# A change to a kernel

A Trainium2 kernel in raw Bass for eight cores. Each change is traced through the code before it is run; then its result is given, and at the end why.

## The inputs

The reference program's inputs, by name, type and shape, before any split over the cores:

~~~text
L0_attn_x: float32 [8, 2048, 1024]
L0_attn_ln_g: float32 [1024]
L0_attn_ln_b: float32 [1024]
L0_attn_Wx: float32 [1024, 1024]
L0_attn_Ww: float32 [1024, 1024]
L0_attn_bw: float32 [1024]
L0_attn_Wk: float32 [1024, 1024]
L0_attn_Wv: float32 [1024, 1024]
L0_attn_Wr: float32 [1024, 1024]
L0_attn_Wo: float32 [1024, 1024]
L0_ffn_ln_gamma: float32 [1024]
L0_ffn_ln_beta: float32 [1024]
L0_ffn_fc1_q: int32 [1024, 4096]
L0_ffn_fc1_scales: float32 [8, 4096]
L0_ffn_fc1_bias: float32 [4096]
L0_ffn_fc2_q: int32 [4096, 1024]
L0_ffn_fc2_scales: float32 [32, 1024]
L0_ffn_fc2_bias: float32 [1024]
~~~

## The kernel

This version passes the check below. Parts that the changes do not touch are left out, as marked.

~~~python
import itertools
import numpy as np
import ml_dtypes
from contextlib import ExitStack
import concourse.bass as bass
import concourse.mybir as mybir
from concourse.bass_utils import run_bass_kernel_spmd
F32 = mybir.dt.float32
F16 = mybir.dt.float16
BF16 = mybir.dt.bfloat16
I32 = mybir.dt.int32
AF = mybir.ActivationFunctionType
ALU = mybir.AluOpType
D = 1024
NH = 16
L = 128
W = 32
NSUB = 4
EPS = 1e-5
KSL = 8
T = 2048
NCH = T // L
K1_C = 64
R_C = 192
DEL_C = 320
EPS_C = 321
ES_C = 322
NE = 324
EST = 324
def build_constants():
    ind = np.triu(np.ones((L, L), np.float32))
    U = np.zeros((L, NE), np.float32)
# ... lines 33 to 43 left out
PRE = [("K", i) for i in range(8)] + [("Z", i) for i in range(2)] + [("R", i) for i in range(2)]
def slot_fill(s):
# ... lines 46 to 49 left out
    blks = [("V", 2 * s), ("V", 2 * s + 1)]
    if 0 < s and s + 1 < NCH:
        blks += [("Z", 2 * s + 2), ("Z", 2 * s + 3)]
    if s == 1:
        blks += [("R", 6), ("R", 7)]
    if 1 < s and p < NCH // 2:
        blks += [("K" if s % 2 == 0 else "R", 4 * p + j) for j in range(4)]
    return [blks[i:i + 1] for i in range(8)]
FILL = [slot_fill(s) for s in range(NCH)]
NF = 4
for _i in range(NF):
    FILL[NCH - 1][3 + _i] = [("F", _i)]
LEAD = [[("O", 2 * s - 2), ("O", 2 * s - 1)] if s else [("R", 2)] for s in range(NCH)]
ORDER = list(PRE)
for _s in range(NCH):
    ORDER += LEAD[_s]
    ORDER += [blk for pt in FILL[_s] for blk in pt]
ORDER += [("O", 2 * NCH - 2), ("O", 2 * NCH - 1)]
BLK_N = {blk: n for n, blk in enumerate(ORDER)}
NPB = 4
NW0 = 27
NDQ = 48
NQ2E = NDQ - 32
XT = [[s + 4] if s + 4 < NCH else [] for s in range(NCH)]
DQ_T = list(range(16, 48)) + list(range(16))
NST = 32
DQ_N = [0, 2, 2] + [3] * 8 + [2, 2, 6, 5, 5]
DQ = [list(range(sum(DQ_N[:s]), sum(DQ_N[:s + 1]))) for s in range(NCH)]
def build():
    nc = bass.Bass("TRN2", target_bir_lowering=False,
                   dynamic_dma_scratch_size=2048)
    ctx = ExitStack()
    def din(name, shape, dt=F32):
        return nc.dram_tensor(name, shape, dt, kind="ExternalInput").ap()
    x = din("x", [T, D])
    cols = din("cols", [128, 128])
    bw = din("bw", [D])
    WxT, Ww = din("WxT", [D, D]), din("Ww", [D, D])
    Wk, Wv, Wr, Wo = (din(n, [D, D]) for n in ("Wk", "Wv", "Wr", "Wo"))
    q1, s1 = din("q1", [D, 4096], I32), din("s1", [8, 4096])
    q2, s2, b2f = din("q2", [4096, D], I32), din("s2", [32, D]), din("b2f", [D])
    c_U = din("c_U", [L, NE], F16)
    c_MSK = din("c_MSK", [L, 128], BF16)
    out = nc.dram_tensor("out", [T, D], F32, kind="ExternalOutput").ap()
    def dram(name, shape, dt):
        return nc.dram_tensor(name, shape, dt, kind="Internal").ap()
    u_d = dram("u_d", [T, D], F32)
    xn2_d = dram("xn2_d", [T, D], BF16)
    w1_d = dram("w1_d", [128, 32 * D], BF16)
    w2_d = dram("w2_d", [128, 32 * D], BF16)
    s1b_d = dram("s1b_d", [8, 4096], BF16)
    s2b_d = dram("s2b_d", [32, D], BF16)
    ARENA = (nc.sbuf_bytes_remaining - 64) & ~31
    arena = nc.alloc_sbuf_tensor("arena", [128, ARENA], mybir.dt.uint8)
    abase = nc.lookup_mloc(arena).addr
    at = [abase]
    def sb(name, shape, dt):
        o = at[0]
        at[0] = (o + int(np.prod(shape[1:])) * mybir.dt.size(dt) + 31) & ~31
        assert at[0] <= abase + ARENA, (name, at[0] - abase)
        return nc.alloc_sbuf_tensor_at(name, shape, dt, offset=o)
    colt = sb("colt", [128, 128], F32)
# ... lines 112 to 130 left out
    sc2 = sb("sc2", [128, D], BF16)
# ... lines 132 to 145 left out
    at[0] = max(at[0], hbase + 28672)
# ... lines 147 to 159 left out
    S = [sb(f"S{i}", [128, 512], BF16) for i in range(2)]
# ... lines 161 to 167 left out
    dqi = [sb(f"dqi{i}", [128, D], I32) for i in range(3)]
    obase = at[0]
    sc1 = sb("sc1", [128, 4 * D], BF16)
    rbase = at[0]
    xr = [sb(f"xr{i}", [128, D], F32) for i in range(3)]
    xn2b = [sb(f"xn2b{i}", [128, D], BF16) for i in range(2)]
    NRA, NRB = 6, 6
    at[0] = ebase
    wsa = [sb(f"wsa{i}", [128, D], F32) for i in range(NRA)]
    assert at[0] <= eend
    at[0] = qbase
    wsb = [sb(f"wsb{i}", [128, D], F32) for i in range(3)]
    at[0] = rbase
    wsb += [sb(f"wsb{i + 3}", [128, D], F32) for i in range(3)]
    xq = [nc.alloc_sbuf_tensor_at(f"xq{i}", [128, D], F32, offset=nc.lookup_mloc(rfm[i]).addr)
          for i in range(2)]
    at[0] = wbase
    fw1 = sb("fw1", [128, 32 * D], BF16)
    assert at[0] == hbase
    fh = sb("fh", [128, 32 * 512], BF16)
    assert at[0] <= xbase
    at[0] = xbase
    fxn2 = [sb("fxn20", [128, KSL * 512], BF16)]
    assert at[0] == dbase
    fw2 = sb("fw2", [128, 32 * D], BF16)
    fu = [sb("fu0", [128, D], F32)]
    assert at[0] <= dend
    at[0] = qbase
    fxn2.append(sb("fxn21", [128, KSL * 512], BF16))
    b2h = sb("b2h", [128, D], F32)
    assert at[0] == obase
    fo = [sb(f"fo{i}", [128, D], F32) for i in range(2)]
    assert at[0] == rbase
    ft = [sb(f"ft{i}", [128, D], F32) for i in range(2)]
    fu += [sb(f"fu{i}", [128, D], F32) for i in range(1, 3)]
    at[0] = obase
    q2i = dqi + [sb(f"q2i{i}", [128, D], I32) for i in range(2)]
    NQ2 = 5
    up = nc.alloc_psum_tensor("up", [128, 1024], F32).ap()
    op = nc.alloc_psum_tensor("op", [128, 512], F32).ap()
    pb = [nc.alloc_psum_tensor(f"pb{i}", [128, 512], F32).ap() for i in range(NPB)]
    tb = nc.alloc_psum_tensor("tb", [128, 512], F32).ap()
    tbb = tb.bitcast(BF16)
    mbanks = [up[:, 0:512], up[:, 512:1024], op, tb] + pb
    f1b = [up[:, 0:512], up[:, 512:1024], op]
    def sem(name):
        return ctx.enter_context(nc.semaphore(name))
    d_c0, d_const, d_bw, d_scl = sem("d_c0"), sem("d_const"), sem("d_bw"), sem("d_scl")
    d_wa = [sem(f"d_wa{i}") for i in range(NRA)]
    d_wb = [sem(f"d_wb{i}") for i in range(NRB)]
    s_init, s_bw = sem("s_init"), sem("s_bw")
    s_ck, s_cw, s_cp = sem("s_ck"), sem("s_cw"), sem("s_cp")
    s_Mmm, s_Mev = sem("s_Mmm"), sem("s_Mev")
    d_x = [sem("d_x0"), sem("d_x1")]
    d_xq = [sem("d_xq0"), sem("d_xq1")]
    s_b1, s_v1, s_p1, s_xn, s_tx, s_xnf = (sem("s_b1"), sem("s_v1"), sem("s_p1"),
                                           sem("s_xn"), sem("s_tx"), sem("s_xnf"))
    s_mm = {kd: sem(f"s_mm{kd}") for kd in "ZKRVO"}
    s_za, s_ze, s_zl, s_sp = sem("s_za"), sem("s_ze"), sem("s_zl"), sem("s_sp")
    s_re, s_rl, s_r, s_k, s_v = sem("s_re"), sem("s_rl"), sem("s_r"), sem("s_k"), sem("s_v")
    s_Emm, s_E, s_kt, s_rt, s_r0 = (sem("s_Emm"), sem("s_E"), sem("s_kt"), sem("s_rt"),
                                    sem("s_r0"))
    s_P, s_pe, s_PV, s_y = sem("s_P"), sem("s_pe"), sem("s_PV"), sem("s_y")
    s_sa, s_Sa, s_Sd, s_S = sem("s_sa"), sem("s_Sa"), sem("s_Sd"), sem("s_S")
    d_xt, d_kh = sem("d_xt"), sem("d_kh")
    d_xr = [sem(f"d_xr{i}") for i in range(3)]
    d_u = [sem(f"d_u{i}") for i in range(3)]
    d_n = [sem("d_n0"), sem("d_n1")]
    s_b2, s_v2, s_p2, s_u, s_b3, s_v3, s_p3 = (sem("s_b2"), sem("s_v2"), sem("s_p2"), sem("s_u"),
                                               sem("s_b3"), sem("s_v3"), sem("s_p3"))
    s_x2 = sem("s_x2")
    d_dqi = [sem(f"d_dqi{i}") for i in range(3)]
    d_sc = sem("d_sc")
    d_q2 = [sem(f"d_q2{i}") for i in range(NQ2)]
    d_dqw = [sem("d_dqw0"), sem("d_dqw1")]
    s_dq = sem("s_dq")
    d_w1 = [sem(f"d_w1{i}") for i in range(4)]
    d_w2 = [sem(f"d_w2{i}") for i in range(4)]
    d_b2 = sem("d_b2")
    d_fx = [sem(f"d_fx{i}") for i in range(2)]
    d_mi = [sem(f"d_mi{j}") for j in range(3)]
    d_o = [sem("d_o0"), sem("d_o1")]
    s_b2h, s_fx, s_f1, s_silu, s_f2 = (sem("s_b2h"), sem("s_fx"), sem("s_f1"),
                                       sem("s_silu"), sem("s_f2"))
    s_xp, s_t, s_bn, s_mv, s_rs = sem("s_xp"), sem("s_t"), sem("s_bn"), sem("s_mv"), sem("s_rs")
    s_id, s_out = sem("s_id"), sem("s_out")
    s_free = {"Z": s_sp, "K": s_k, "R": s_re, "V": s_v, "O": s_u, "F": s_silu}
    s_mm["F"] = s_f1
    def tx_bank(c):
        return op.bitcast(BF16) if c in (1, 3) else tbb
    def x_home(c):
        if c in (2, 3):
            return xq[c - 2], 1, d_xq[c - 2]
        return xb[c % 2], (c // 2 if c >= 4 else 1), d_x[c % 2]
    def sync_prog(e):
        def x_load(c):
            dst, _, done = x_home(c)
            if c >= 4:
                e.wait_ge(s_xn, 1 + (c - 4) if c < 6 else c - 1)
            e.dma_start(out=dst[:, :], in_=x[L * c:L * (c + 1), :]).then_inc(done, 16)
        def wk_load(n):
            if n >= NRA:
                e.wait_ge(s_ck, n - NRA + 1)
            e.dma_start(out=wsa[n % NRA][:, :],
                        in_=Wk[128 * n:128 * (n + 1), :]).then_inc(d_wa[n % NRA], 16)
        def ww_load(n):
            h, j = n // 4, n % 4
            r = 8 + n
            if r - NRA < 8:
                e.wait_ge(s_ck, r - NRA + 1)
            else:
                e.wait_ge(s_cw, r - NRA - 7)
            e.dma_start(out=wsa[r % NRA][:, :].rearrange("q (a f) -> q a f", a=2),
                        in_=Ww[256 * j:256 * (j + 1), 512 * h:512 * (h + 1)].rearrange(
                            "(a q) f -> q a f", q=128)).then_inc(d_wa[r % NRA], 16)
        def wb_load(n):
            if n >= NRB:
                e.wait_ge(s_cp, n - NRB + 1)
            src = (WxT, Wr, Wv, Wo)[n // 8]
            e.dma_start(out=wsb[n % NRB][:, :],
                        in_=src[128 * (n % 8):128 * (n % 8 + 1), :]).then_inc(d_wb[n % NRB], 16)
# ... lines 289 to 291 left out
        for n in range(3):
            wk_load(n)
        x_load(2)
        wk_load(3)
        x_load(3)
        for n in range(4, 8):
            wk_load(n)
# ... lines 299 to 305 left out
        for n in range(4, 8):
            ww_load(n)
        for dst, src in ((cU, c_U), (msk, c_MSK)):
            e.dma_start(out=dst[:, :], in_=src).then_inc(d_const, 16)
        for n in range(8, 16):
            wb_load(n)
        x_load(4)
        for n in range(16, 24):
            wb_load(n)
        x_load(5)
        for n in range(24, 32):
            wb_load(n)
        k_transpose(e, 0)
        e.wait_ge(s_cp, 28)
        xr_load(e, 0)
        e.wait_ge(d_scl, 32)
        e.dma_start(out=sc1[:, :], in_=s1b_d.unsqueeze(1).broadcast_to(
            [8, 16, 4096])).then_inc(d_sc, 16)
        e.dma_start(out=sc2[:, :], in_=s2b_d.unsqueeze(1).broadcast_to(
            [32, 4, D])).then_inc(d_sc, 16)
        for s in range(NCH):
            for c in XT[s]:
                if s:
                    xn_transpose(e, c)
            if s == 0:
                e.wait_ge(s_cp, 32)
                for t in range(3):
                    dq_load(e, t)
            else:
                xr_load(e, s)
            if s + 6 < NCH:
                x_load(s + 6)
            if s == 14:
                e.wait_ge(s_mm["R"], 32)
                e.wait_ge(s_mm["V"], 28)
                e.wait_ge(d_n[0], 16 * 2)
                e.wait_ge(d_n[1], 16 * 2)
                fx_load(e, 0)
            if 0 < s < NCH - 1:
                k_transpose(e, s)
            for t in DQ[s][:1]:
                dq_store(e, t)
            if s >= 2:
                attn_stores(e, s - 2)
            for t in DQ[s][1:]:
                dq_store(e, t)
            if s == 15:
                e.wait_ge(s_mm["Z"], 32)
                w1_load(e, 2)
        sync_ffn(e)
    def xr_load(e, s):
        if s >= 3:
            e.wait_ge(d_u[s % 3], 16 * (s // 3))
        e.dma_start(out=xr[s % 3][:, :],
                    in_=x[L * s:L * (s + 1), :]).then_inc(d_xr[s % 3], 16)
    def xn_transpose(e, c):
        p, t0 = c // 2, 128 * (c % 2)
        e.wait_ge(s_xn, c + 1)
        if p >= 3:
            e.wait_ge(s_mm["V"], 4 * (p - 2))
        e.dma_start_transpose(out=xn_fm[p % 3][:, :, t0:t0 + 128],
                              in_=xn_tm[:, :]).then_inc(d_xt, 16)
    def k_transpose(e, c):
        e.wait_ge(s_kt, 4 * (c + 1))
        if c:
            e.wait_ge(s_sa, c)
        e.dma_start_transpose(out=khtm[:, :].rearrange("q (k f) -> q k f", k=KSL),
                              in_=kt3[:, :, :].rearrange("q k t -> q (k t)")).then_inc(d_kh, 16)
    def attn_stores(e, c):
        e.wait_ge(s_u, 2 * (c + 1))
        e.dma_start(out=u_d[L * c:L * (c + 1), :], in_=xr[c % 3][:, :]).then_inc(d_u[c % 3], 16)
        e.wait_ge(s_x2, c + 1)
        e.dma_start(out=xn2_d[L * c:L * (c + 1), :],
                    in_=xn2b[c % 2][:, :]).then_inc(d_n[c % 2], 16)
    def dq_load(e, n):
        t = DQ_T[n]
        if t < 32:
            blk, j = t // 8, t % 8
            src = q1[128 * j:128 * (j + 1), 1024 * blk:1024 * (blk + 1)]
        else:
            src = q2[128 * (t - 32):128 * (t - 31), :]
        e.dma_start(out=dqi[n % 3][:, :], in_=src).then_inc(d_dqi[n % 3], 16)
    def dq_store(e, n):
        t = DQ_T[n]
        e.wait_ge(s_dq, n + 1)
        if n < NST:
            dst = w1_d if t < 32 else w2_d
            e.dma_start(out=dst[:, D * (t % 32):D * (t % 32 + 1)],
                        in_=dqw[n % 2][:, :]).then_inc(d_dqw[n % 2], 16)
        if n + 3 < NDQ:
            dq_load(e, n + 3)
    def fx_load(e, g):
        e.dma_start_transpose(out=fxn2[g % 2][:, :].rearrange("q (k t) -> q k t", k=KSL),
                              in_=xn2_d[512 * g:512 * (g + 1), :]).then_inc(d_fx[g % 2], 16)
    def w1_load(e, b):
        for t in range(2):
            e.wait_ge(d_dqw[t], 16 * 4 * (b - 1))
        e.dma_start(out=fw1[:, 8192 * b:8192 * (b + 1)],
                    in_=w1_d[:, 8192 * b:8192 * (b + 1)]).then_inc(d_w1[b], 16)
    def q2_load(e, m):
        e.dma_start(out=q2i[m % NQ2][:, :],
                    in_=q2[128 * (NQ2E + m):128 * (NQ2E + m + 1), :]).then_inc(d_q2[m % NQ2], 16)
    def u_load(e, c):
        e.dma_start(out=fu[c % 3][:, :],
                    in_=u_d[L * c:L * (c + 1), :]).then_inc(d_mi[c % 3], 16)
    def sync_ffn(e):
        e.wait_ge(s_mm["V"], 32)
        w1_load(e, 3)
        attn_stores(e, NCH - 2)
        for m in range(NQ2):
            q2_load(e, m)
        e.wait_ge(s_sp, 32)
        e.wait_ge(s_r, 32)
        e.wait_ge(d_xt, 16 * (NCH - 5))
        e.wait_ge(s_kt, 4 * NCH)
        e.wait_ge(s_rt, 2 * NCH)
        for t in range(2):
            e.wait_ge(d_dqw[t], 16 * NST // 2)
        for b in range(4):
            e.dma_start(out=fw2[:, 4096 * b:4096 * (b + 1)],
                        in_=w2_d[:, 4096 * b:4096 * (b + 1)]).then_inc(d_w2[b], 16)
        for m in range(NQ2, 8):
            e.wait_ge(s_dq, NDQ + m - NQ2 + 1)
            q2_load(e, m)
        attn_stores(e, NCH - 1)
        for m in range(8, 32 - NQ2E):
            e.wait_ge(s_dq, NDQ + m - NQ2 + 1)
            q2_load(e, m)
        for b in range(3):
            e.wait_ge(d_u[b], 16 * (6 if b == 0 else 5))
        for b in range(2):
            e.wait_ge(d_n[b], 16 * 8)
        for c in range(3):
            u_load(e, c)
        e.wait_ge(s_dq, NDQ + 32 - NQ2E)
        e.dma_start(out=b2h[:, :], in_=b2f[None, :].broadcast_to([128, D])).then_inc(d_b2, 16)
        fx_load(e, 1)
        for g in range(4):
            if g in (1, 2):
                e.wait_ge(s_f1, 32 * g)
                fx_load(e, g + 1)
            for c in range(4 * g, 4 * g + 4):
                if c == NCH - 1:
                    break
                e.wait_ge(s_out, c + 1)
                e.dma_start(out=out[L * c:L * (c + 1), :],
                            in_=fo[c % 2][:, :]).then_inc(d_o[c % 2], 16)
                if c + 3 < NCH:
                    u_load(e, c + 3)
        for h in range(2):
            e.wait_ge(s_out, NCH + h)
            e.dma_start(out=out[L * (NCH - 1):L * NCH, 512 * h:512 * (h + 1)],
                        in_=fo[1][:, 512 * h:512 * (h + 1)]).then_inc(d_o[1], 16)
        e.wait_ge(d_o[0], 16 * 8)
        e.wait_ge(d_o[1], 16 * 9)
    def tensor_prog(e):
# ... lines 462 to 465 left out
        for k in range(KSL):
            e.wait_ge(s_ck, k + 1)
            for m in range(4):
                for q in range(2):
                    f0 = D * k + 128 * (2 * m + q)
                    ins = e.matmul(pb[m][:, 256 * q:256 * (q + 1)], wK[:, f0:f0 + 128],
                                   xn_fm[0][:, k, :], start=(k == 0 and q == 0),
                                   stop=(k == KSL - 1), skip_group_check=True)
                if k == KSL - 1:
                    ins.then_inc(s_mm["K"], 1)
            if k == 2:
                tensor_xT(e, 2)
# ... lines 478 to 494 left out
        for h in range(2):
            kb = (6, 4)[h]
            for k in range(KSL):
                if h == 0:
                    e.wait_ge(s_cp, k + 1)
                e.wait_ge(s_cw, 4 * h + k // 2 + 1)
                if k < kb:
# ... lines 502 to 512 left out
    def tensor_xT(e, c):
        e.wait_ge(s_xn, c + 1)
        if c == 4:
            e.wait_ge(s_Mev, 16)
        if c >= 2:
            e.wait_ge(s_xnf, c - 1)
        for k in range(KSL):
            ins = e.transpose(tx_bank(c)[:, 128 * k:128 * (k + 1)], xn_tm[:, 128 * k:128 * (k + 1)],
                              idn[:, :])
        ins.then_inc(s_tx, 1)
    def tensor_block(e, blk):
        kd, idx = blk
# ... lines 525 to 532 left out
        if kd == "O":
            c, h = idx // 2, idx % 2
            e.wait_ge(s_y, 2 * c + 2)
            if idx == 0:
                e.wait_ge(s_cp, 32)
            for k in range(KSL):
                ins = e.matmul(bank, yfm[c % 2][:, 128 * k:128 * (k + 1)],
                               wO[:, D * k + 512 * h:D * k + 512 * (h + 1)], start=(k == 0),
                               stop=(k == KSL - 1), skip_group_check=True)
        elif kd in "ZV":
# ... lines 543 to 547 left out
            if kd == "V" and idx == 0:
                e.wait_ge(s_cp, 24)
            xs = xn_fm[(c // 2) % 3]
            t0 = 128 * (c % 2)
# ... lines 552 to 558 left out
        else:
# ... lines 560 to 562 left out
            if kd == "R" and idx == 0:
                e.wait_ge(s_cp, 16)
            for q in range(2):
                f0 = 128 * (2 * m + q)
                for k in range(KSL):
                    ins = e.matmul(bank[:, 256 * q:256 * (q + 1)], w[:, D * k + f0:D * k + f0 + 128],
                                   xn_fm[p % 3][:, k, :], start=(k == 0), stop=(k == KSL - 1),
                                   skip_group_check=True)
        ins.then_inc(s_mm[kd], 1)
    def tensor_E(e, c, sl):
        if c == 0 and sl == 0:
            e.wait_ge(d_const, 32)
        if sl < 2:
            if c:
                e.wait_ge(s_pe, 2 * c)
        else:
            e.wait_ge(s_E, 8 * c + sl - 1)
        e.wait_ge(s_sp, 2 * c + 1 + sl // 4)
        e.matmul(up[:, 512 * (sl % 2):512 * (sl % 2) + NE], spb[c % 2][:, 128 * sl:128 * (sl + 1)],
                 cU[:, :], start=True, stop=True, skip_group_check=True).then_inc(s_Emm, 1)
# ... lines 583 to 600 left out
    def tensor_PV(e, c, hh):
# ... lines 602 to 615 left out
        for q in range(4):
            sl = 4 * hh + q
            for u in range(2):
                h = 2 * sl + u
                ins = e.matmul(op[64 * u:64 * u + 64, 128 * q:128 * (q + 1)],
                               vtm[c % 2][:, 64 * h:64 * (h + 1)],
                               pev[hh][:, 512 * u + 128 * q:512 * u + 128 * (q + 1)],
                               start=False, stop=(q == 3), skip_group_check=True)
        ins.then_inc(s_PV, 1)
    def tensor_sadd(e, c):
        e.wait_ge(d_kh, 16 * (c + 1))
        if c:
            e.wait_ge(s_S, c)
        else:
            e.wait_ge(s_xnf, 5)
        for h in range(NH):
            ins = e.matmul(tb[64 * (h % 2):64 * (h % 2) + 64, 64 * (h // 2):64 * (h // 2) + 64],
                           khtm[:, 64 * h:64 * (h + 1)], vtm[c % 2][:, 64 * h:64 * (h + 1)],
                           start=True, stop=True, skip_group_check=True)
        ins.then_inc(s_sa, 1)
    def tensor_slot(e, s):
        def fill(i):
            for blk in FILL[s][i]:
                tensor_block(e, blk)
# ... lines 640 to 665 left out
    def tensor_f1(e, g, n, bank):
        fx = fxn2[g % 2]
        if g == 0 and n % 8 == 0:
            if n < 16:
                e.wait_ge(s_dq, NST + n + 8)
            else:
                e.wait_ge(d_w1[n // 8], 16)
        for k in range(KSL):
            if n == 0:
                e.wait_ge(s_fx, KSL * g + k + 1)
            c0 = 8192 * (n // 8) + 1024 * k + 128 * (n % 8)
            ins = e.matmul(bank, fw1[:, c0:c0 + 128],
                           fx[:, 512 * k:512 * (k + 1)], start=(k == 0),
                           stop=(k == KSL - 1), skip_group_check=True)
        ins.then_inc(s_f1, 1)
    def tensor_ffn(e):
        e.wait_ge(s_pe, 2 * NCH)
        for g in range(4):
            for n in range(NF if g == 0 else 0, 32):
                N = 32 * g + n
                if N == NF + 2:
                    tensor_block(e, ("O", 2 * NCH - 2))
                    tensor_block(e, ("O", 2 * NCH - 1))
                    e.wait_ge(s_y, 2 * NCH)
                if N >= NF + 3:
                    e.wait_ge(s_silu, N - 2)
                tensor_f1(e, g, n, f1b[(N - NF) % 3])
            if g == 0:
                e.wait_ge(s_v, 2 * NCH)
                e.wait_ge(s_u, 2 * NCH)
            for j in range(4):
                for hf in range(2):
                    i = 2 * (4 * g + j) + hf
                    if i >= 4:
                        e.wait_ge(s_t, i - 3)
                    for k in range(32):
                        if j == 0 and hf == 0:
                            e.wait_ge(s_silu, 32 * g + k + 1)
                        if i == 0 and k < NQ2E and k % 4 == 0:
                            e.wait_ge(d_w2[k // 4], 16)
                        if i == 0 and k >= NQ2E:
                            e.wait_ge(s_dq, NDQ + k - NQ2E + 1)
                        ins = e.matmul(pb[i % 4], fh[:, 512 * k + 128 * j:512 * k + 128 * (j + 1)],
                                       fw2[:, D * k + 512 * hf:D * k + 512 * (hf + 1)],
                                       start=(k == 0), stop=(k == 31), skip_group_check=True)
                    ins.then_inc(s_f2, 1)
    def vector_prog(e):
        e.memset(ones, 1.0).then_inc(s_init, 1)
        e.memset(nhalf[:, :], -0.5).then_inc(s_init, 1)
        e.memset(S[0][:, :], 0.0).then_inc(s_init, 1)
        vector_ln1(e, 0)
        vector_ln1(e, 1)
        vector_xnf(e, 0)
        vector_xnf(e, 1)
        vector_ln1(e, 2)
        vector_ln1(e, 3)
        vector_xnf(e, 2)
        vector_xnf(e, 3)
        for n in range(8):
            h, j = n // 4, n % 4
            r = 8 + n
            e.wait_ge(d_wa[r % NRA], 16 * (r // NRA + 1))
            e.tensor_copy(out=wV[:, 2 * D * j:2 * D * (j + 1)].rearrange("q (a f) -> q a f", a=2)
                          [:, :, 512 * h:512 * (h + 1)],
                          in_=wsa[r % NRA][:, :].rearrange("q (a f) -> q a f", a=2)).then_inc(s_cw, 1)
        e.wait_ge(d_bw, 32)
        for h in range(2):
            e.tensor_copy(out=bwrow[0:1, 512 * h:512 * (h + 1)],
                          in_=zs[h][0:1, :]).then_inc(s_bw, 1)
        vector_ln1(e, 4)
        for blk in PRE:
            vector_block(e, blk)
        for s in range(NCH):
            vector_slot(e, s)
        vector_ln2(e, NCH - 1)
        vector_u(e, NCH - 1)
        for m in range(4):
            vector_dequant2(e, m)
        for m in range(4, 32 - NQ2E):
            vector_dequant2(e, m)
        vector_ffn(e)
    def vector_ln1(e, c):
        m = mv1[c % 2]
        xt, n, landed = x_home(c)
        e.wait_ge(landed, 16 * n)
        for h in range(2):
            e.bn_stats(out=bn1[:, 6 * h:6 * h + 6],
                       in_=xt[:, 512 * h:512 * (h + 1)]).then_inc(s_b1, 1)
        e.wait_ge(s_b1, 3 * c + 2)
        if c >= 2:
            e.wait_ge(s_p1, 2 * (c - 1))
        e.bn_aggr(out=m[:, 0:2], in_=bn1[:, :]).then_inc(s_b1, 1)
        e.wait_ge(s_b1, 3 * c + 3)
        e.tensor_scalar(out=m[:, 2:3], in0=m[:, 1:2], scalar1=(1.0 + EPS), scalar2=EPS * EPS,
                        op0=ALU.mult, op1=ALU.add).then_inc(s_v1, 1)
    def vector_xnf(e, c):
        p = c // 2
        t0 = 128 * (c % 2)
        if c < 5:
            e.wait_ge(s_tx, c + 1)
        else:
            e.wait_ge(d_xt, 16 * (c - 4))
        if c == 0:
            e.wait_ge(d_c0, 16)
        for k in range(KSL):
            xf = xn_fm[p % 3][:, k, t0:t0 + 128]
            ins = e.tensor_scalar(out=xf,
                                  in0=tx_bank(c)[:, 128 * k:128 * (k + 1)] if c < 5 else xf, scalar1=gcol[:, k:k + 1],
                                  scalar2=bcol[:, k:k + 1], op0=ALU.mult, op1=ALU.add)
        ins.then_inc(s_xnf, 1)
    def vector_block(e, blk):
        kd, idx = blk
        bank = pb[BLK_N[blk] % NPB]
        c, h = idx // 2, idx % 2
        if kd == "Z":
            e.wait_ge(s_zl, idx + 1)
            if c >= 2:
                e.wait_ge(s_Emm, 8 * (c - 1))
            e.scalar_tensor_tensor(out=spb[c % 2][:, 512 * h:512 * (h + 1)], in0=bank, scalar=0.0,
                                   in1=zs[idx % 2][:, :], op0=ALU.max,
                                   op1=ALU.add).then_inc(s_sp, 1)
    def vector_kt(e, c, hh):
        p, t0 = c // 2, 128 * (c % 2)
        a, b = 4 * hh, 4 * hh + 4
        Ec = Eb[c % 2]
        e.wait_ge(s_E, 8 * c + b)
        e.wait_ge(s_k, 4 * p + 2 * (hh + 1))
        e.wait_ge(s_r, 4 * p + 2 * (hh + 1))
        if c:
            e.wait_ge(s_P, 2 * c - 1 + hh)
            if hh == 0:
                e.wait_ge(d_kh, 16 * c)
                e.wait_ge(s_r0, 2 * c)
        for h, kh in enumerate((ktil, kt3)):
            n = 64 * (h + 1)
            e.tensor_mul(out=kh[:, a:b, :], in0=kfm[p % 2][:, a:b, t0:t0 + n],
                         in1=Ec[:, a:b, K1_C * h:K1_C * h + n]).then_inc(s_kt, 1)
        e.tensor_mul(out=rtil[:, a:b, :], in0=rfm[p % 2][:, a:b, t0:t0 + 128],
                     in1=Ec[:, a:b, R_C:R_C + 128]).then_inc(s_rt, 1)
    def vector_pe(e, c, hh):
        if c == 0 and hh == 0:
            e.wait_ge(d_const, 32)
        e.wait_ge(s_P, 2 * c + hh + 1)
        if c:
            e.wait_ge(s_PV, 2 * c - 1 + hh)
        e.tensor_tensor(out=pev[hh][:, :].rearrange("q (n t) -> q n t", t=128),
                        in0=up.rearrange("q (n t) -> q n t", t=128),
                        in1=msk[:, :].unsqueeze(1).broadcast_to([128, 8, 128]),
                        op=ALU.mult).then_inc(s_pe, 1)
    def vector_state(e, c):
        e.wait_ge(s_sa, c + 1)
        e.tensor_tensor(out=Sa[:, :].rearrange("q (s n) -> q s n", n=64),
                        in0=tb.rearrange("q (s n) -> q s n", n=64),
                        in1=Eb[c % 2][:, :, EPS_C:EPS_C + 1].broadcast_to([128, KSL, 64]),
                        op=ALU.mult).then_inc(s_Sa, 1)
        e.wait_ge(s_Sa, c + 1)
        e.wait_ge(s_Sd, c + 1)
        if c:
            e.wait_ge(s_PV, 2 * c)
        e.tensor_add(out=S[(c + 1) % 2][:, :], in0=Sd[:, :], in1=Sa[:, :]).then_inc(s_S, 1)
    def vector_ln2(e, c):
        m = mv2[c % 2]
        for h in range(2):
            e.wait_ge(s_mm["O"], 2 * c + h + 1)
            e.bn_stats(out=bn2[:, 6 * h:6 * h + 6],
                       in_=pb[BLK_N[("O", 2 * c + h)] % NPB]).then_inc(s_b2, 1)
        e.wait_ge(s_b2, 3 * c + 2)
        if c >= 2:
            e.wait_ge(s_p2, 2 * (c - 1))
        e.bn_aggr(out=m[:, 0:2], in_=bn2[:, :]).then_inc(s_b2, 1)
        e.wait_ge(s_b2, 3 * c + 3)
        e.tensor_scalar_add(out=m[:, 2:3], in0=m[:, 1:2], scalar1=EPS).then_inc(s_v2, 1)
    def vector_u(e, c):
        xu = xr[c % 3]
        e.wait_ge(s_p2, 2 * c + 1)
        e.wait_ge(d_xr[c % 3], 16 * (c // 3 + 1))
        for h in range(2):
            e.scalar_tensor_tensor(out=xu[:, 512 * h:512 * (h + 1)],
                                   in0=pb[BLK_N[("O", 2 * c + h)] % NPB], scalar=rs2[c % 2][:, 0:1],
                                   in1=xu[:, 512 * h:512 * (h + 1)], op0=ALU.mult,
                                   op1=ALU.add).then_inc(s_u, 1)
            e.wait_ge(s_u, 2 * c + h + 1)
            e.bn_stats(out=bn3[:, 6 * h:6 * h + 6],
                       in_=xu[:, 512 * h:512 * (h + 1)]).then_inc(s_b3, 1)
        m = mv3[c % 2]
        e.wait_ge(s_b3, 3 * c + 2)
        if c >= 2:
            e.wait_ge(s_p3, 3 * (c - 1))
        e.bn_aggr(out=m[:, 0:2], in_=bn3[:, :]).then_inc(s_b3, 1)
        e.wait_ge(s_b3, 3 * c + 3)
        e.tensor_scalar_add(out=m[:, 2:3], in0=m[:, 1:2], scalar1=EPS).then_inc(s_v3, 1)
        e.tensor_scalar(out=m[:, 3:4], in0=m[:, 1:2], scalar1=(1.0 + EPS), scalar2=EPS * EPS,
                        op0=ALU.mult, op1=ALU.add).then_inc(s_v3, 1)
    def vector_dequant(e, n):
        b, t = n % 2, DQ_T[n]
        if n == 0:
            e.wait_ge(d_sc, 32)
        e.wait_ge(d_dqi[n % 3], 16 * (n // 3 + 1))
        if n >= NST:
            if t % 8 == 0:
                kd = "KR"[t // 8]
                e.wait_ge(s_mm[kd], 32)
            dst = fw1[:, D * t:D * (t + 1)]
        else:
            if n >= 2:
                e.wait_ge(d_dqw[b], 16 * (n // 2))
            dst = dqw[b][:, :]
        scl = sc1[:, D * (t // 8):D * (t // 8 + 1)] if t < 32 else sc2[:, :]
        e.scalar_tensor_tensor(out=dst, in0=dqi[n % 3][:, :], scalar=-128.0, op0=ALU.add,
                               in1=scl, op1=ALU.mult).then_inc(s_dq, 1)
    def vector_dequant2(e, m):
        k = NQ2E + m
        e.wait_ge(d_q2[m % NQ2], 16 * (m // NQ2 + 1))
        if m == 0:
            e.wait_ge(s_mm["O"], 2 * NCH)
            for b in range(2):
                e.wait_ge(d_dqw[b], 16 * NST // 2)
        e.scalar_tensor_tensor(out=fw2[:, D * k:D * (k + 1)], in0=q2i[m % NQ2][:, :],
                               scalar=-128.0, op0=ALU.add, in1=sc2[:, :],
                               op1=ALU.mult).then_inc(s_dq, 1)
    def vector_slot(e, s):
        dq = iter(DQ[s])
        def fill(i):
            for blk in FILL[s][i]:
                vector_block(e, blk)
        def dequant(n=1):
            for t in itertools.islice(dq, n):
                vector_dequant(e, t)
        if 0 < s and s + 4 < NCH:
            vector_ln1(e, s + 4)
        if s:
            vector_ln2(e, s - 1)
        vector_kt(e, s, 0)
        if s:
            vector_u(e, s - 1)
        vector_kt(e, s, 1)
        dequant()
        fill(2)
        vector_pe(e, s, 0)
        for c in XT[s]:
            vector_xnf(e, c)
        if s:
            fill(3)
        fill(4)
        vector_pe(e, s, 1)
        fill(5)
        if s == NCH - 2:
            vector_fx(e, 0)
        dequant(1)
        dequant(5)
        if s + 1 < NCH:
            vector_state(e, s)
    def vector_fx(e, g):
        e.wait_ge(d_fx[g % 2], 16 * (g // 2 + 1))
        for k in range(KSL):
            sl = fxn2[g % 2][:, 512 * k:512 * (k + 1)]
            e.tensor_scalar(out=sl, in0=sl, scalar1=g2col[:, k:k + 1], scalar2=b2col[:, k:k + 1],
                            op0=ALU.mult, op1=ALU.add).then_inc(s_fx, 1)
    def vector_ffn(e):
        e.wait_ge(d_b2, 16)
        e.tensor_scalar_mul(out=b2h[:, :], in0=b2h[:, :], scalar1=0.5).then_inc(s_b2h, 1)
        for c in range(NCH):
            b, q = c % 2, c % 3
            e.wait_ge(s_xp, 2 * (c + 1))
            for hf in range(2):
                i = 2 * c + hf
                tl = ft[b][:, 512 * hf:512 * (hf + 1)]
                e.wait_ge(s_f2, i + 1)
                e.scalar_tensor_tensor(out=tl, in0=pb[i % 4], scalar=0.5, op0=ALU.mult,
                                       in1=tl, op1=ALU.add).then_inc(s_t, 1)
                e.wait_ge(s_t, i + 1)
                if c >= 2 and hf == 0:
                    e.wait_ge(s_mv, c - 1)
                e.bn_stats(out=bnst[:, 12 * b + 6 * hf:12 * b + 6 * hf + 6],
                           in_=tl).then_inc(s_bn, 1)
            e.wait_ge(s_bn, 2 * (c + 1))
            if c >= 2:
                e.wait_ge(s_rs, 4 * (c - 1))
            e.bn_aggr(out=mv[:, 2 * b:2 * b + 2],
                      in_=bnst[:, 12 * b:12 * (b + 1)]).then_inc(s_mv, 1)
            if c % 4 == 0 and c // 4 + 1 < 4:
                vector_fx(e, c // 4 + 1)
            e.wait_ge(d_mi[q], 16 * (c // 3 + 1))
            for h in range(1 if c < NCH - 1 else 2):
                fs = slice(0, D) if c < NCH - 1 else slice(512 * h, 512 * (h + 1))
                e.wait_ge(s_id, c + 1 + h)
                e.tensor_add(out=fo[b][:, fs], in0=fo[b][:, fs], in1=fu[q][:, fs]).then_inc(s_out, 1)
# ... lines 953 to 971 left out
    def scalar_block(e, blk):
        kd, idx = blk
        bank = pb[BLK_N[blk] % NPB]
        if kd == "F":
            if idx == 0:
                e.wait_ge(d_c0, 16)
                e.wait_ge(s_S, NCH - 1)
                e.wait_ge(s_PV, 2 * NCH - 2)
            e.wait_ge(s_f1, idx + 1)
            e.activation(out=fh[:, 512 * idx:512 * (idx + 1)], in_=bank, func=AF.Silu,
                         bias=b1col[:, idx:idx + 1]).then_inc(s_silu, 1)
        if kd == "Z":
            z = zs[idx % 2]
            e.wait_ge(s_mm["Z"], idx + 1)
            if idx >= 2:
                e.wait_ge(s_sp, idx - 1)
# ... lines 988 to 992 left out
        elif kd == "K":
            p, m = idx // 4, idx % 4
            e.wait_ge(s_mm["K"], idx + 1)
            if p >= 2:
                e.wait_ge(s_kt, 4 * 2 * (p - 1))
            e.activation(out=kfm[p % 2][:, 2 * m:2 * m + 2, :].rearrange("q s t -> q (s t)"),
                         in_=bank, func=AF.Identity).then_inc(s_k, 1)
        elif kd == "V":
            c, h = idx // 2, idx % 2
            e.wait_ge(s_mm["V"], idx + 1)
            if c >= 2:
                e.wait_ge(s_sa, c - 1)
            e.activation(out=vtm[c % 2][:, 512 * h:512 * (h + 1)], in_=bank,
                         func=AF.Identity).then_inc(s_v, 1)
        elif kd == "R":
            p, m = idx // 4, idx % 4
            e.wait_ge(s_mm["R"], idx + 1)
            if idx:
                e.wait_ge(s_r, idx)
# ... lines 1012 to 1019 left out
    def scalar_E(e, c, sl):
        e.wait_ge(s_Emm, 8 * c + sl + 1)
        if c >= 2 and sl == 0:
            e.wait_ge(s_S, c - 1)
            e.wait_ge(s_kt, 4 * (c - 1))
            e.wait_ge(s_rt, 2 * (c - 1))
            e.wait_ge(s_r0, 2 * (c - 1))
        e.activation(out=Eb[c % 2][:, sl, 0:NE],
                     in_=up[:, 512 * (sl % 2):512 * (sl % 2) + NE], func=AF.Exp).then_inc(s_E, 1)
    def scalar_y(e, c, hh):
        e.wait_ge(s_PV, 2 * c + hh + 1)
        if c >= 2:
            e.wait_ge(s_mm["O"], 2 * (c - 1))
        e.activation(out=yfm[c % 2][:, 512 * hh:512 * (hh + 1)], in_=op,
                     func=AF.Identity).then_inc(s_y, 1)
    def scalar_x2(e, c):
        e.wait_ge(s_p3, 3 * (c + 1))
        e.wait_ge(s_u, 2 * (c + 1))
        if c >= 2:
            e.wait_ge(d_n[c % 2], 16 * (c // 2))
        e.activation(out=xn2b[c % 2][:, :].rearrange("q (j k r) -> q k j r", j=8, k=8),
                     in_=xr[c % 3][:, :].rearrange("q (k j r) -> q k j r", j=8, k=8),
                     func=AF.Identity, scale=m3c[:, 4 * c + 1:4 * c + 2], bias=nm3[c % 2][:, 0:1]).then_inc(s_x2, 1)
    def scalar_slot(e, s):
        def fill(i):
            for blk in FILL[s][i]:
                scalar_block(e, blk)
# ... lines 1047 to 1071 left out
    def scalar_ffn(e):
        for g in range(4):
            for n in range(NF if g == 0 else 0, 32):
# ... lines 1075 to 1077 left out
                if n == NF and g == 0:
                    e.wait_ge(s_PV, 2 * NCH)
                    e.wait_ge(s_r0, 2 * NCH)
                if n == NF + 7 and g == 0:
# ... lines 1082 to 1090 left out
    def scalar_out(e, c):
        b = c % 2
        e.wait_ge(s_rs, 4 * (c + 1))
        if c >= 2:
            e.wait_ge(d_o[b], 16 * (c // 2))
        for h in range(1 if c < NCH - 1 else 2):
            fs = slice(0, D) if c < NCH - 1 else slice(512 * h, 512 * (h + 1))
            e.activation(out=fo[b][:, fs], in_=ft[b][:, fs], func=AF.Identity,
                         scale=rs[:, 4 * b + 1:4 * b + 2],
                         bias=rs[:, 4 * b + 3:4 * b + 4]).then_inc(s_id, 1)
    def gpsimd_prog(e):
# ... lines 1102 to 1106 left out
        for n in range(32):
# ... lines 1108 to 1113 left out
            e.tensor_copy(out=dst[:, D * k:D * (k + 1)],
                          in_=wsb[n % NRB][:, :]).then_inc(s_cp, 1)
            if n == NW0:
                gpsimd_r0(e, 0, 0)
                gpsimd_r0(e, 0, 1)
        for s in range(NCH):
# ... lines 1120 to 1128 left out
            if s + 1 < NCH:
# ... lines 1130 to 1132 left out
                e.tensor_tensor(out=Sd[:, :].rearrange("q (s n) -> q s n", n=64),
                                in0=S[s % 2][:, :].rearrange("q (s n) -> q s n", n=64),
                                in1=Eb[s % 2][:, :, DEL_C:DEL_C + 1].broadcast_to([128, KSL, 64]),
                                op=ALU.mult).then_inc(s_Sd, 1)
        gpsimd_ln2(e, NCH - 1)
        gpsimd_ln3(e, NCH - 1)
        gpsimd_ffn(e)
    def gpsimd_xn(e, c):
# ... lines 1141 to 1145 left out
        e.tensor_scalar(out=r[:, 1:2], in0=m[:, 0:1], scalar1=r[:, 0:1], scalar2=-1.0,
                        op0=ALU.mult, op1=ALU.mult).then_inc(s_p1, 1)
        e.wait_ge(s_p1, 2 * c + 2)
        if 0 < c < 6:
# ... lines 1150 to 1152 left out
        e.tensor_scalar(out=xn_tm[:, :], in0=x_home(c)[0][:, :], scalar1=r[:, 0:1],
                        scalar2=r[:, 1:2], op0=ALU.mult, op1=ALU.add).then_inc(s_xn, 1)
    def gpsimd_r0(e, c, hh):
        a, b = 4 * hh, 4 * hh + 4
        e.wait_ge(s_rt, 2 * c + hh + 1)
        if c:
            e.wait_ge(s_PV, 2 * c - 1 + hh)
        e.tensor_tensor(out=rt0[:, a:b, :].rearrange("q s (i t) -> q s i t", t=64),
                        in0=rtil[:, a:b, :].rearrange("q s (i t) -> q s i t", t=64),
                        in1=Eb[c % 2][:, a:b, ES_C:ES_C + 2].unsqueeze(3).broadcast_to(
                            [128, 4, 2, 64]), op=ALU.mult).then_inc(s_r0, 1)
    def gpsimd_ln2(e, c):
        m = mv2[c % 2]
        e.wait_ge(s_v2, c + 1)
        if c >= 2:
            e.wait_ge(s_u, 2 * (c - 1))
        e.tensor_tensor(out=rs2[c % 2][:, :], in0=m[:, 2:3], in1=nhalf[:, 0:1],
                        op=ALU.pow).then_inc(s_p2, 1)
        e.wait_ge(s_p2, 2 * c + 1)
        e.tensor_scalar(out=m3c[:, 4 * c + 3:4 * c + 4], in0=m[:, 0:1], scalar1=rs2[c % 2][:, 0:1],
                        scalar2=-1.0, op0=ALU.mult, op1=ALU.mult).then_inc(s_p2, 1)
    def gpsimd_ln3(e, c):
        m = mv3[c % 2]
# ... lines 1176 to 1179 left out
        e.tensor_scalar(out=m3c[:, 4 * c + 2:4 * c + 3], in0=m[:, 0:1],
                        scalar1=m3c[:, 4 * c:4 * c + 1], scalar2=-1.0, op0=ALU.mult,
                        op1=ALU.mult).then_inc(s_p3, 1)
        if c >= 2:
            e.wait_ge(s_x2, c - 1)
        e.tensor_scalar(out=nm3[c % 2][:, 0:1], in0=m[:, 0:1],
                        scalar1=m3c[:, 4 * c + 1:4 * c + 2], scalar2=-1.0, op0=ALU.mult,
                        op1=ALU.mult).then_inc(s_p3, 1)
    def gpsimd_ffn(e):
        e.wait_ge(s_b2h, 1)
        gpsimd_pre(e, 0)
        for c in range(NCH):
# ... lines 1192 to 1203 left out
            e.tensor_scalar(out=rs[:, 4 * b + 2:4 * b + 3], in0=mv[:, 2 * b:2 * b + 1],
                            scalar1=rs[:, 4 * b + 1:4 * b + 2], scalar2=-1.0,
                            op0=ALU.mult, op1=ALU.mult).then_inc(s_rs, 1)
            e.wait_ge(s_rs, 4 * c + 3)
            e.tensor_add(out=rs[:, 4 * b + 3:4 * b + 4], in0=rs[:, 4 * b + 2:4 * b + 3],
                         in1=m3c[:, 4 * c + 3:4 * c + 4]).then_inc(s_rs, 1)
    def gpsimd_pre(e, c):
        b, q = c % 2, c % 3
        e.wait_ge(d_mi[q], 16 * (c // 3 + 1))
        if c >= 2:
            e.wait_ge(s_id, c - 1)
        e.tensor_scalar(out=ft[b][:, :], in0=fu[q][:, :],
                        scalar1=m3c[:, 4 * c:4 * c + 1], scalar2=m3c[:, 4 * c + 2:4 * c + 3],
                        op0=ALU.mult, op1=ALU.add).then_inc(s_xp, 1)
        e.wait_ge(s_xp, 2 * c + 1)
        e.tensor_add(out=ft[b][:, :], in0=ft[b][:, :], in1=b2h[:, :]).then_inc(s_xp, 1)
# ... lines 1220 to 1226 left out
def by_group(v):
    v = np.reshape(v, (8, 8, 16)).transpose(1, 0, 2)
    return np.ascontiguousarray(np.reshape(v, (KSL, 128)).T)
def hidden(a):
    lead = np.shape(a)[:-1]
    a = np.reshape(a, lead + (32, 32, 4))
    return np.ascontiguousarray(np.swapaxes(a, -3, -2)).reshape(lead + (4096,))
# ... lines 1234 to 1252 left out
        q2=np.ascontiguousarray(np.reshape(L0_ffn_fc2_q, (32, 32, 4, D)).transpose(
            1, 0, 2, 3)).reshape(4096, D),
# ... lines 1255 to 1262 left out
~~~

## The check

Each version is built for the chip and then run in the instruction-level simulator with its race detector on. The run must end, and the outputs must be finite and agree with the reference within bounds. A version can fail by a data race, a semaphore race, a deadlock, NaN or inf, wrong values, a read of memory that it has not written, or a refusal by the build. The simulator fills memory that was never written with NaN and refuses most reads of bytes that still belong to an earlier tile.

## Change 1, to the kernel above

~~~diff
--- before.py
+++ after.py
@@ -73,7 +73,7 @@
 XT = [[s + 4] if s + 4 < NCH else [] for s in range(NCH)]
 DQ_T = list(range(16, 48)) + list(range(16))
 NST = 32
-DQ_N = [0, 2, 2] + [3] * 8 + [2, 2, 6, 5, 5]
+DQ_N = [0, 2, 2] + [3] * 8 + [2, 2, 8, 3, 5]
 DQ = [list(range(sum(DQ_N[:s]), sum(DQ_N[:s + 1]))) for s in range(NCH)]
 def build():
     nc = bass.Bass("TRN2", target_bir_lowering=False,
~~~

### Trace

1. The diff has one hunk: `DQ_N` changes its tail from `[2, 2, 6, 5, 5]` to `[2, 2, 8, 3, 5]`. It feeds `DQ`, read by `vector_slot` (dequantisation) and by the sync slot loop (`dq_store`, `dq_load`). Touched: `dqi[0..2]`, `d_dqi`, `s_dq`, `fw1` and, downstream, `q2_load`.

2. Lists. The sum stays 0+2+2+24+2+2+8+3+5 = 48 over 16 slots. Slots 0 to 10 hold n = 0..27, slot 11 28 and 29, slot 12 30 and 31. Slot 13 now holds 32..39 (before, 32..37), slot 14 holds 40..42 (before, 38..42), and slot 15 still holds 43..47. The totals agree.

3. Can the vector engine consume eight in a slot? `vector_slot` has `dequant()`, `dequant(1)` and `dequant(5)`, each an `islice` over `iter(DQ[s])`. That takes at most 1+1+5 = 7. The old maximum, 6, fitted. In slot 13 it takes 32, 33, then 34..38. n = 39 is dropped, and slot 14 makes a fresh iterator at 40.

4. Sync still walks all of `DQ[13]`. `dq_store(39)` waits `s_dq >= 40`. Slot 13 ends with `s_dq` = 39, so sync stalls until slot 14's first dequantisation. Does that one need anything sync has not yet issued? n = 40 waits `d_dqi[1] >= 16 * 14`; load 40 came from `dq_store(37)`, whose wait of 38 is met. `vector_kt(14)` needs `d_kh` 224, from `k_transpose(13)`, issued earlier in sync slot 13. `vector_u(13)` needs `xr_load(13)`, also issued. t = 8 waits `s_mm["R"] >= 32`; the line defining p in `slot_fill` is left out, but sync waits on the same count in slot 14 ahead of its stores. So n = 40 runs, `s_dq` becomes 40, and sync continues.

5. What does `dq_store(39)` do then? `dq_load(e, 42)` writes `dqi[0]`, where load 39 (issued by `dq_store(36)`) also wrote. In the ordinary pattern `vector_dequant(n)` waits `d_dqi[n % 3]` for the landing and then increments `s_dq`, so the next load into that buffer follows the previous one's completion. For n = 39 that wait, `d_dqi[0] >= 16 * 14`, never executes.

6. Does another line order load 39 before load 42? n = 40 waits only `d_dqi[1]`; n = 38 waits `d_dqi[2]`; n = 36 waits `d_dqi[0] >= 208`, the landing of load 36. The next wait on `d_dqi[0]` is n = 42's, for 240, which comes after both are issued. The two share the sync queue, but the Trainium skill's DMA page says two DMAs through the same engine or queue are not ordered, and only a wait on the completion semaphore orders them. Two unordered writes cover all of `dqi[0]`.

7. Semaphore side: 240 requires all fifteen loads into buffer 0, so n = 42 cannot pass on a partial mixture of increments.

8. Follow the missing increment. After slot 14 `s_dq` = 42; `dq_store(42)` waits 43, met by n = 43 in slot 15, whose load came from `dq_store(40)`. Loads 44 to 47 follow stores 41 to 44, whose waits of 42 to 45 are met. After slot 15 `s_dq` = 47.

9. `dq_store(47)` waits `s_dq >= 48`. The next printed increment is in `vector_dequant2(0)`, which waits `d_q2[0] >= 16`. That load is `q2_load(e, 0)` in `sync_ffn`, behind `dq_store(47)` on sync. Sync waits for vector and vector for sync: a hang on every schedule, unless execution stops sooner.

10. `fw1` tile t = 7 (columns 7168..8191) also stays undequantised. F blocks in slot 15 wait `s_dq >= 40`, which passes, and at k = 7 read those columns. Wrong values follow, behind the race in time.

11. Weighing: the overlapping loads into `dqi[0]` meet in sync slot 13's tail, before the slot 15 hang. Both faults follow from the same dropped index. The unordered DMA writes come first, with a race detector running; should the detector take one queue as ordered, the hang at `dq_store(47)` would be the result instead. The forecast is a data race on `dqi[0]`, with the deadlock next.

Verdict before the run: it fails with a data race (chance of passing: 2 in 100).

### Result

The version read memory that it had not written, or went out of bounds.

~~~text
RuntimeError: Attempt to read data for sbuf tensor fw1_130 (id: 94) accessed memory that's potentially conflicting with
  - wK_68 (line 110, 
~~~

## Trying a fix

Steps 3 and 10 found it: `vector_slot` takes at most seven of the eight indices in `DQ[13]`, so n = 39 never writes `fw1` columns 7168 to 8191. `wK_68` (line 110) still owns those bytes when `fw1_130` is read; the message is cut. The slot needs capacity for eight.

~~~diff
--- before.py
+++ after.py
@@ -913,5 +913,5 @@
             vector_fx(e, 0)
         dequant(1)
-        dequant(5)
+        dequant(6)
         if s + 1 < NCH:
             vector_state(e, s)
~~~

The three calls now take 1+1+6 = 8, so every index in `DQ` runs, each load into `dqi` is awaited, and `s_dq` reaches 48 before `dq_store(47)` needs it. The new risk is n = 40 first in slot 14, waiting for `s_mm["R"]` 32; `vector_kt(14, 1)` already waited for `s_r` 32, so that cannot block. Loads 40 to 42 are issued by stores 37 to 39. A pass is very likely. Chance of passing: 95 in 100.

The patched version passed the check.

The run confirms that with room for eight the whole check passes; the patched version was not run on a chip. It cures the fault and gives up none of the requested 8, 3, 5 split. The forecast's "cannot block" rests partly on left-out lines, where `s_r` is raised. The limit stays a bare number: an assertion that no entry of `DQ_N` exceeds 8 belongs beside that list.

## Why change 1 failed

The deciding rule is the check's: most reads of bytes that still belong to an earlier tile are refused, the matmul's read of `fw1` here among them. Why no wait stopped the reader follows from the code. `s_dq` counts increments, not tiles. It is 39 after slot 13, and entry 40 makes it 40, which meets `e.wait_ge(s_dq, NST + n + 8)` for n = 0 with tile 7 missing. Before the change the peak of six in `DQ_N` kept within the seven that the calls could take.

A chip would be harmed too (not run): old `wK` values serve as fc1 weights, and later `dq_store(47)` waits for 48 while `s_dq` stays at 47.

The trace in hindsight. Step 10 had the fault but called it "Wrong values" without applying the check's own rule on bytes of an earlier tile. `fw1` is placed at `wbase`, and the wait on `s_mm["K"]` before its first writes shows a reused area.

Step 6 is also weak. It finds no line that orders load 39 before load 42. Yet load 40 follows 39 on the same queue, and both cover 128 partitions, so by the Trainium skill's DMA page each runs on the same 16 engines. That page also says that an engine's semaphore write lands only after every earlier write from that engine. Entry 40 waits `d_dqi[1]` for 224, then raises `s_dq` to the 40 that `dq_store(39)` needs before issuing load 42. The chain orders the pair, so step 11's leading race falls.

Step 9's hang holds in the code but comes after this read. The patched version lacks it: slot 15 ends at `s_dq` = 48, which `dq_store(47)` needs.

To carry over. When a schedule table changes, compare each entry with the most its consumer can take per slot, not only the sum. If an item is dropped, find which later count-based wait is met without it, and whether its unwritten bytes still belong to another tensor.
